# A change to a kernel

A Trainium2 kernel in Tile for eight cores. Each change is traced through the code before it is run; then its result is given, and at the end why.

## The inputs

From the reference program:

~~~python
kernel_name = 'mk_cond_resid_d1_seqx_r4_586c96'
~~~

The reference program's inputs, by name, type and shape, before any split over the cores:

~~~text
x: bfloat16 [128, 64, 1024]
cond_512: bfloat16 [128, 128]
L0_cond_weights: bfloat16 [4, 64, 64, 3]
L0_cond_biases: bfloat16 [4, 64]
L0_cond_mod_w: bfloat16 [4, 64, 128]
L0_cond_mod_b: bfloat16 [4, 64]
~~~

## The kernel

This version passes the check below.

~~~python
from concourse import mybir
import concourse.bass as bass
from concourse.libnrt import ArmIdentity
from concourse.kernels.custom_comms.operand import get_peer_info
from concourse.masks import make_identity
ET = mybir.EngineType
AF = mybir.ActivationFunctionType
OP = mybir.AluOpType
BF = mybir.dt.bfloat16
F32 = mybir.dt.float32
CHIP = [list(range(8))]
NPAIR = 8
NB = 2 * NPAIR
def input_shard_spec():
    return {"x": (("core_a", "core_b", "hbm"), None, None), "cond_512": (("core_a", "core_b", "hbm"), None)}
def kernel(tc, ins, outs):
    nc = tc.nc
    x, cond = ins["x"], ins["cond_512"]
    wts, bia, mw, mb = ins["L0_cond_weights"], ins["L0_cond_biases"], ins["L0_cond_mod_w"], ins["L0_cond_mod_b"]
    out = outs[0]
    mm = nc.tensor.matmul
    V, A, P = nc.vector, nc.scalar, nc.gpsimd
    xv = x[:, :, :].rearrange("(j s) c l -> (s c) j l", s=2)
    ov = out[:, :, :].rearrange("(k j s) c l -> s j c k l", k=8, s=2)
    pa = {ArmIdentity(k, n=128).logical: ArmIdentity(k, n=128).pa for k in range(128)}
    LO, HI = slice(0, 64), slice(64, 128)
    HALF = (LO, HI)
    with tc.sbuf_pool(name="cst", bufs=1) as cst, tc.sbuf_pool(name="wk", bufs=4) as wk, \
            tc.psum_pool(name="ps", bufs=1) as ps, \
            tc.manual_schedule(engines={ET.PE, ET.Activation, ET.DVE, ET.Pool}):
        BUFS = {"l1": 2, "h": 1, "lt": 1, "z": 2, "m": 2}
        def psum(tag):
            return ps.tile([128, 512], F32, name="ps_" + tag, tag=tag, bufs=BUFS[tag])
        def sb(shape, name, dt=BF):
            return cst.tile(shape, dt, name=name)
        WN = sb([128, 2, 192], "WN")
        CN = sb([16, 128], "CN")
        MW = sb([128, 2, 128], "MW")
        MBI = sb([4, 2, 64], "MBI")
        X = sb([128, NPAIR, 1024], "X")
        wsrc = wts[:, :, :, :].rearrange("(m a) o i k -> (a o) m (i k)", a=2)
        nc.sync.dma_start(out=MW[:], in_=mw[:, :, :].rearrange("(a l) i s -> (l i) a s", l=2))
        nc.sync.dma_start(out=CN[:], in_=cond[:, :])
        nc.sync.dma_start(out=WN[:], in_=wsrc)
        nc.sync.dma_start(out=MBI[:, 0, :], in_=mb[:, :])
        nc.sync.dma_start(out=MBI[:, 1, :], in_=bia[:, :])
        nc.sync.dma_start(out=X[:, 0, :], in_=xv[:, 0, :])
        nc.sync.dma_start(out=X[:, 1, :], in_=xv[:, 1, :])
        nc.sync.dma_start(out=X[:, 2:5, :], in_=xv[:, 2:5, :])
        nc.sync.dma_start(out=X[:, 5:8, :], in_=xv[:, 5:8, :])
        WNv = WN[:, :, :].rearrange("p l (i k) -> p l k i", k=3)
        def wt(l, k):
            return WNv[HALF[l % 2], l // 2, k, :]
        WZ = sb([128, 512], "WZ")
        EPS = sb([128, 1], "EPS", F32)
        DUM = sb([128, 1], "DUM", F32)
        V.memset(EPS[:], 576e-8)
        V.memset(WZ[:], 0.0)
        A.activation(DUM[:], EPS[:], AF.Sqrt)
        pwarm = psum("z")
        def filler(dst, n, cols=512):
            for _ in range(n):
                mm(dst[:, 0:cols], WZ[:, 0:128], WZ[:, 0:cols], start=True, stop=True)
        filler(pwarm, 4)
        filler(pwarm, 1, 96)
        I1 = sb([128, 128], "I1")
        make_identity(nc, I1[:])
        I2 = sb([128, 64], "I2")
        ISS = sb([128, 3, 64], "ISS")
        P1B = sb([128, 5, 64], "P1B")
        P2 = sb([128, 3, 64], "P2")
        P3O = sb([128, 4, 64], "P3O")
        G4 = sb([128, 4, 64], "G4")
        P3F = sb([128, 6, 64], "P3F")
        K2N = sb([64, 6, 64], "K2N")
        HSB = [sb([128, 6, 64], f"HS{q}") for q in range(3)]
        XBS = sb([128, NPAIR, 2, 10], "XBS")
        Y1B = sb([64, NPAIR, 2, 2, 8], "Y1B")
        Y2B = sb([128, NPAIR, 2, 2, 8], "Y2B")
        Y3B = sb([128, NPAIR, 2, 2, 10], "Y3B")
        for t in (P1B, G4, *HSB):
            V.memset(t[:], 0.0)
        for t in (XBS, Y1B, Y2B, Y3B, P3F):
            P.memset(t[:], 0.0)
        V.tensor_tensor(I2[:], I1[:, 0:64], I1[:, 64:128], OP.add)
        for q, v in enumerate((.25, .75, .25)):
            V.tensor_scalar(ISS[:, q, :], I2[:], v, None, OP.mult)
        def fir(dst, l, order, k, h):
            w = HALF[l % 2]
            q, c = (((0, 0), (1, 1), (1, 0)), ((0, 1), (0, 0), (1, 1)))[order[h]][k]
            mm(dst[HALF[h], q * 64:q * 64 + 128], wt(l, k), ISS[w, c:c + 2, :].rearrange("p q o -> p (q o)"),
               start=(k == 0), stop=(k == 2), skip_group_check=True)
        S = sb([128, 4, 16], "S", F32)
        S2 = sb([128, 4, 16], "S2")
        E1 = sb([128, 16], "E1", F32)
        E2 = sb([128, 16], "E2", F32)
        E3 = sb([128, 16], "E3", F32)
        B2 = sb([128, 16], "B2")
        Q2 = sb([128, 16], "Q2")
        BN = sb([128, 4, 16], "BN")
        S1P = sb([128, NPAIR], "S1P", F32)
        D4P = sb([128, NPAIR], "D4P", F32)
        NR = sb([128, 4, 16], "NR", F32)
        D = sb([128, 4, 16], "D", F32)
        MT = sb([128, 272], "MT")
        SQ = sb([128, 2, 192], "SQ")
        WS = sb([128, 2, 64], "WS")
        BC = sb([128, 4], "BC", F32)
        S2T = sb([128, 16], "S2T")
        WS2 = sb([64, 64], "WS2")
        NR2 = sb([128, 1], "NR2", F32)
        BN0 = sb([128, 16], "BN0", F32)
        SQv = SQ[:, :, :].rearrange("p l (i k) -> p l k i", k=3)
        pt = psum("z")
        mm(pt[:, 0:128], MW[:, 0, :], I1[:], start=True, stop=True)
        mm(pt[:, 128:256], MW[:, 1, :], I1[:], start=True, stop=True)
        mm(pt[:, 256:272], CN[:], I1[0:16, 0:16], start=True, stop=True)
        A.activation(MT[:], pt[:, 0:272], AF.Copy)
        V.tensor_tensor(SQ[:, 1, :], WN[:, 1, :], WN[:, 1, :], OP.mult)
        A.activation(SQ[:, 0, :], WN[:, 0, :], AF.Square)
        fill = psum("l1")
        filler(fill, 1)
        filler(fill, 1, 128)
        psS = psum("m")
        for h in range(2):
            mm(psS[HALF[h], 0:64], MBI[:, 0, :], I1[0:4, 0:4].unsqueeze(2).broadcast_to([4, 4, 16]), start=True, stop=False, skip_group_check=True)
        for l in (2, 0, 1, 3):
            for h in range(2):
                mm(psS[HALF[h], l * 16:l * 16 + 16], MT[:, l * 64:l * 64 + 64], MT[:, 256:272], start=False, stop=(l == 3), skip_group_check=True)
        pbi = psum("z")
        for h in range(2):
            mm(pbi[HALF[h], 0:4], MBI[:, 1, :], I1[0:4, 0:4], start=True, stop=True)
        V.tensor_copy(S[:, :, :].rearrange("p l b -> p (l b)"), psS[:, 0:64])
        A.activation(S2T[:], S[:, 2, :], AF.Square)
        V.tensor_copy(BC[:], pbi[:, 0:4])
        for s in range(2):
            P.tensor_copy(S1P[HALF[s], :], S[HALF[s], 0, s::2])
        P.tensor_tensor(E2[:], S[:, 1, :], S[:, 2, :], OP.mult)
        P.tensor_scalar(B2[:], S[:, 2, :], BC[:, 1:2], 2.0, OP.mult, OP.mult)
        pq, pg = psum("m"), psum("lt")
        p0, p3o = psum("l1"), psum("h")
        kp = ((0, 1), (None, 0), (2, None), (1, 2))
        def raw0(k, h):
            mm(p0[HALF[h], k * 64:k * 64 + 64], wt(0, k), I2[LO, :], start=True, stop=True)
        def raw2(q, h):
            k = kp[q][h]
            mm(p3o[HALF[h], q * 64:q * 64 + 64], wt(2, k or 0), (WZ[LO, 0:64] if k is None else I2[LO, :]), start=True, stop=True)
        def pow2(dst, l, k):
            mm(dst, SQv[HALF[l % 2], l // 2, k, :], I2[HALF[l % 2], :], start=(k == 0), stop=(k == 2))
        pw2 = psum("z")
        for k in range(3):
            fir(pq, 1, (0, 1), k, 0)
            raw2(k, 1)
            fir(pq, 1, (0, 1), k, 1)
            pow2(pw2[LO, 0:64], 2, k)
        A.activation(WS2[:], pw2[LO, 0:64], AF.Copy)
        pw = psum("z")
        raw2(3, 1)
        for q in range(4):
            raw2(q, 0)
            if q < 3:
                pow2(pw[HI, 0:64], 1, q)
        for k in range(3):
            pow2(pw[LO, 0:64], 0, k)
            pow2(pw[HI, 64:128], 3, k)
        A.activation(P3O[:, :, :].rearrange("p k o -> p (k o)"), p3o[:, 0:256], AF.Copy)
        for k in range(3):
            pow2(pw[LO, 64:128], 2, k)
        A.activation(WS[:, :, :].rearrange("p l o -> p (l o)"), pw[:, 0:128], AF.Copy)
        for k in range(3):
            raw0(k, 0)
            fir(pg, 3, (1, 0), k, 0)
            raw0(k, 1)
            fir(pg, 3, (1, 0), k, 1)
        A20 = wk.tile([128, 3, 64], BF, name="A2")
        V.tensor_scalar(A20[:, :, :].rearrange("p k o -> p (k o)"), pq[:, 0:192], S[:, 1, 0:1], S[:, 2, 0:1], OP.mult, OP.mult)
        V.tensor_tensor(S2[:], S[:], S[:], OP.mult)
        V.tensor_copy(P1B[:, 1:4, :].rearrange("p k o -> p (k o)"), p0[:, 0:192])
        psD2 = psum("z")
        for h in range(2):
            mm(psD2[HALF[h], 0:1], WS2[:], S2T[LO, 0:1], start=True, stop=True)
        A.activation(NR2[:], psD2[:, 0:1], AF.Sqrt, bias=EPS[:])
        psD = psum("m")
        def stage_w1(j):
            P1S = wk.tile([128, 5, 64], BF, name="P1S")
            V.tensor_scalar(P1S[:, :, :].rearrange("p k o -> p (k o)"), P1B[:, :, :].rearrange("p k o -> p (k o)"), S1P[:, j:j + 1], None, OP.mult)
            return P1S
        def stage_l1(j, P1S, pl=None, segs=((0, 511),)):
            pl = pl or [psum("l1"), psum("l1")]
            for lo, n in segs:
                for d in range(4):
                    for s in range(2):
                        mm(pl[s][:, lo:lo + n], P1S[HALF[s], d:d + 2, :].rearrange("p k o -> p (k o)"), X[HALF[s], j, d + 2 * lo:d + 2 * lo + 2 * n - 1:2],
                           start=(d == 0), stop=(d == 3), skip_group_check=True)
            return pl
        def stage_a2(b, eng=V):
            A2 = wk.tile([128, 3, 64], BF, name="A2")
            a, p = A2[:, :, :].rearrange("p k o -> p (k o)"), P2[:, :, :].rearrange("p k o -> p (k o)")
            if eng is A:
                A.activation(a, p, AF.Copy, scale=E2[:, b:b + 1])
            else:
                eng.tensor_scalar(a, p, E2[:, b:b + 1], None, OP.mult)
            return A2
        def stage_h(b, A2):
            ph = psum("h")
            a = A2[:, :, :].rearrange("p k o -> p (k o)")
            mm(ph[:, 0:192], P3O[:, 2:4, :].rearrange("p k o -> p (k o)"), a, start=True, stop=False, skip_group_check=True)
            mm(ph[:, 64:256], P3O[:, 0:2, :].rearrange("p k o -> p (k o)"), a, start=False, stop=True, skip_group_check=True)
            return ph
        def stage_hs(b, ph):
            A.activation(HSB[b % 3][:, 1:5, :].rearrange("p k o -> p (k o)"), ph[:, 0:256], AF.Copy, scale=E3[:, b:b + 1])
        def stage_c(b):
            pc = psum("lt")
            g = G4[:, :, :].rearrange("p k o -> p (k o)")
            for q in range(5):
                mm(pc[:, q * 64:q * 64 + 256], HSB[b % 3][:, 4 - q:6 - q, :].rearrange("p k o -> p (k o)"), g, start=(q == 0), stop=(q == 4), skip_group_check=True)
            return pc
        def stage_lt(b, pc, split=False):
            LT = wk.tile([128, 8, 64], BF, name="LT")
            lt = LT[:, :, :].rearrange("p k o -> p (k o)")
            if split:
                for q in range(2):
                    A.activation(lt[:, q * 256:q * 256 + 256], pc[:, q * 256:q * 256 + 256], AF.Copy, scale=E1[:, b:b + 1])
            else:
                A.activation(lt, pc[:], AF.Copy, scale=E1[:, b:b + 1])
            return LT
        def stage_y(b, pl):
            Y1 = wk.tile([128, 512], BF, name="Y1")
            A.activation(Y1[:, 0:511], pl[b % 2][:, 0:511], AF.Identity, bias=BN0[:, b:b + 1])
            return Y1
        def stage_xz(j):
            XZ = wk.tile([128, 1024], BF, name="XZ")
            V.tensor_scalar(XZ[:, 4:1020], X[:, j, 4:1020], BZ[:, j:j + 1], None, OP.add)
            return XZ
        def stage_z(b, LT, Y1, XZ):
            j, s = divmod(b, 2)
            r = HALF[s]
            pz = psum("z")
            for e in range(4):
                mm(pz[:, 0:508], LT[:, 2 * e:2 * e + 2, :].rearrange("p k o -> p (k o)"), Y1[:, e:e + 508], start=(e == 0), stop=(e == 3))
            for par, rr in ((1, LO), (0, HI)):
                c = slice(4 + par, 1019 + par, 2)
                V.scalar_tensor_tensor(O[r, j, c], pz[rr, 0:508], D4P[r, j:j + 1], XZ[r, c], OP.mult, OP.add)
        O = sb([128, NPAIR, 1024], "O")
        OE = sb([64, 520], "OE")
        BZ = sb([128, NPAIR], "BZ", F32)
        def boundary(j0, j1, eng=V):
            n = j1 - j0
            b0, b1 = 2 * j0, 2 * j1
            jj = slice(j0, j1)
            sp = S1P[:, jj].unsqueeze(2).broadcast_to([128, n, 8])
            eng.tensor_tensor(XBS[:, jj, 0, 2:10], X[:, jj, 0:8], sp, OP.mult)
            eng.tensor_tensor(XBS[:, jj, 1, 0:8], X[:, jj, 1016:1024], sp, OP.mult)
            yield
            for s in range(2):
                p1 = psum("m" if s == 0 or j0 else "h")
                r = HALF[s]
                w = n * 16
                pv = p1[0:64, 0:w].rearrange("p (j a k) -> p j a k", j=n, a=2)
                for k in range(3):
                    for a in range(2):
                        mm(pv[:, :, a, :], P1B[r, k + 1, :], XBS[r, jj, a, k:k + 8], start=(k == 0 and a == 0), stop=False, skip_group_check=True)
                mm(p1[0:64, 0:w], I1[r, s * 64:s * 64 + 64], BN[r, 0, b0 + s:b1:2].unsqueeze(2).broadcast_to([64, n, 16]),
                   start=False, stop=True, skip_group_check=True)
                V.tensor_tensor(Y1B[:, jj, s, :, :].rearrange("p j a k -> p j (a k)")[:, :, 1:15], p1[0:64, 0:w].rearrange("p (j c) -> p j c", j=n)[:, :, 1:15],
                                E1[0:64, b0 + s:b1:2].unsqueeze(2).broadcast_to([64, n, 14]), OP.mult)
            yield
            p2 = psum("m")
            w = n * 24
            y1 = Y1B[:, jj, :, :, :].rearrange("p j s a k -> p (j s a) k")
            for d, t in ((0, 4), (1, 2), (2, 0)):
                mm(p2[:, 0:w], K2N[:, t:t + 2, :].rearrange("p k o -> p (k o)"), y1[:, :, d:d + 6], start=(d == 0), stop=(d == 2))
            bb = slice(b0, b1)
            Y2T = wk.tile([128, 2 * n, 12], BF, name=f"Y2T{j0}")
            V.tensor_tensor(Y2T[:], p2[:, 0:w].rearrange("p (b c) -> p b c", b=2 * n), E2[:, bb].unsqueeze(2).broadcast_to([128, 2 * n, 12]), OP.mult)
            y2 = Y2B[:, jj, :, :, :].rearrange("p j s a k -> p (j s) a k")
            V.tensor_tensor(y2[:, :, :, 1:7], Y2T[:, :, :].rearrange("p b (a k) -> p b a k", a=2), B2M[:, bb], OP.add)
            yield
            p3 = psum("m")
            y2m = Y2B[:, jj, :, :, :].rearrange("p j s a k -> p (j s a) k")
            for d in range(3):
                mm(p3[:, 0:w], P3F[:, 2 * d:2 * d + 2, :].rearrange("p k o -> p (k o)"), y2m[:, :, d:d + 6], start=(d == 0), stop=False)
            mm(p3[:, 0:w], I1[:], BN[:, 2, bb].unsqueeze(2).broadcast_to([128, 2 * n, 12]), start=False, stop=True)
            p3v = p3[:, 0:w].rearrange("p (b a k) -> p b a k", b=2 * n, a=2)
            y3 = Y3B[:, jj, :, :, :].rearrange("p j s a k -> p (j s) a k")
            for h in range(2):
                r = HALF[h]
                V.tensor_tensor(y3[r, :, :, 2 - h:8 - h], p3v[r], E3[r, bb].unsqueeze(2).unsqueeze(3).broadcast_to([64, 2 * n, 2, 6]), OP.mult)
            yield
            p4 = psum("m")
            p4v = p4[:, 0:n * 8].rearrange("p (j a k) -> p j a k", j=n, a=2)
            for s in range(2):
                r = HALF[s]
                for a, q in ((0, 0), (1, 2)):
                    for m in range(4):
                        mm(p4v[r, :, a, :], G4[:, m, :], Y3B[:, jj, s, a, q + m:q + m + 4], start=(m == 0 and a == 0), stop=False, skip_group_check=True)
                mm(p4[r, 0:n * 8], I1[:, 0:64], BN[:, 3, b0 + s:b1:2].unsqueeze(2).broadcast_to([128, n, 8]), start=False, stop=True, skip_group_check=True)
            ZB = wk.tile([128, n, 8], F32, name=f"ZB{j0}")
            V.tensor_tensor(ZB[:], p4[:, 0:n * 8].rearrange("p (j k) -> p j k", j=n), D4P[:, jj].unsqueeze(2).broadcast_to([128, n, 8]), OP.mult)
            if j0 == 0:
                V.tensor_tensor(OE[:, 0:4], ZB[LO, 0, 0:4], X[LO, 0, 0:4], OP.add)
                V.tensor_tensor(OE[:, 516:520], ZB[LO, 0, 4:8], X[LO, 0, 1020:1024], OP.add)
            V.tensor_tensor(O[:, jj, 0:4], ZB[:, :, 0:4], X[:, jj, 0:4], OP.add)
            V.tensor_tensor(O[:, jj, 1020:1024], ZB[:, :, 4:8], X[:, jj, 1020:1024], OP.add)
        a2s, w1s, xz, ys, lts, pls = {}, {}, {}, {}, {}, {}
        early, late = boundary(0, 2, P), boundary(2, NPAIR)
        w1s[0] = stage_w1(0)
        ph = stage_h(0, A20)
        pls[0] = [psum("l1"), psum("l1")]
        for l in range(4):
            for h in range(2):
                mm((psD2, psD)[l % 2][HALF[h], l * 16 + 16:l * 16 + 32], WS[HALF[l % 2], l // 2, :], S2[HALF[l % 2], l, :], start=True, stop=True)
        for q, t in enumerate((psD2, psD)):
            A.activation(NR[:, q::2, :], t[:, 16:80].rearrange("p (l b) -> p l b", l=4)[:, q::2, :], AF.Sqrt, bias=EPS[:])
        A.activation(G4[LO, 1:4, :].rearrange("p k o -> p (k o)"), pg[LO, 0:192], AF.Copy, scale=.5)
        A.activation(G4[HI, 0:3, :].rearrange("p k o -> p (k o)"), pg[HI, 0:192], AF.Copy, scale=.5)
        P.tensor_scalar(BN0[:], NR[:, 0, :], BC[:, 0:1], None, OP.mult)
        P.tensor_tensor(BN[:], NR[:], BC[:].unsqueeze(2).broadcast_to([128, 4, 16]), OP.mult)
        D0 = sb([128, 1], "D0", F32)
        V.reciprocal(D0[:], NR2[:])
        V.tensor_scalar(HSB[0][:, 1:5, :].rearrange("p k o -> p (k o)"), ph[:, 0:256], S[:, 3, 0:1], D0[:], OP.mult, OP.mult)
        next(early)
        P.tensor_scalar(Q2[:], S[:, 2, :], BC[:, 1:2], 0.25, OP.mult, OP.mult)
        B2M = sb([128, 16, 2, 6], "B2M")
        P.tensor_copy(B2M[:], B2[:].unsqueeze(2).unsqueeze(3).broadcast_to([128, 16, 2, 6]))
        P.tensor_tensor(B2M[LO, :, 0, 0], B2[LO, :], Q2[LO, :], OP.subtract)
        P.tensor_tensor(B2M[HI, :, 1, 5], B2[HI, :], Q2[HI, :], OP.subtract)
        stage_l1(0, w1s[0], pls[0], segs=((127, 259),))
        A.activation(P2[:, :, :].rearrange("p k o -> p (k o)"), pq[:, 0:192], AF.Copy)
        a2s[1] = stage_a2(1, A)
        ys[0] = wk.tile([128, 512], BF, name="Y1")
        A.activation(ys[0][:, 127:386], pls[0][0][:, 127:386], AF.Identity, bias=BN0[:, 0:1])
        V.reciprocal(D[:, :, :].rearrange("p l b -> p (l b)"), NR[:, :, :].rearrange("p l b -> p (l b)"))
        V.tensor_tensor(E1[:], D[:, 0, :], D[:, 1, :], OP.mult)
        V.tensor_tensor(E3[:], D[:, 2, :], S[:, 3, :], OP.mult)
        for s in range(2):
            V.tensor_copy(D4P[HALF[s], :], D[HALF[s], 3, s::2])
        pb = psum("m")
        for d in range(2):
            mm(pb[:, 0:16], P3O[:, 2 * d:2 * d + 2, :].rearrange("p k o -> p (k o)"), B2[:], start=(d == 0), stop=False)
        mm(pb[:, 0:16], I1[:], BN[:, 2, :], start=False, stop=True)
        Y3I = sb([128, 16], "Y3I")
        V.tensor_tensor(Y3I[:], pb[:, 0:16], E3[:], OP.mult)
        lts[0] = stage_lt(0, stage_c(0), split=True)
        pb2 = psum("m")
        for s in range(2):
            for m in range(4):
                mm(pb2[HALF[s], 0:8], G4[:, m, :], Y3I[:, s::2], start=(m == 0), stop=False)
            mm(pb2[HALF[s], 0:8], I1[:, 0:64], BN[:, 3, s::2], start=False, stop=True)
        w1s[1] = stage_w1(1)
        V.tensor_tensor(BZ[:], pb2[:, 0:8], D4P[:], OP.mult)
        XZ0 = sb([128, 1600], "XZ0")
        V.tensor_scalar(XZ0[:, 260:764], X[:, 0, 260:764], BZ[:, 0:1], None, OP.add)
        xz[0] = XZ0
        def zmm(dst, lo, n):
            for e in range(4):
                mm(dst, lts[0][:, 2 * e:2 * e + 2, :].rearrange("p k o -> p (k o)"), ys[0][:, e + lo:e + lo + n], start=(e == 0), stop=(e == 3))
        def ends(t):
            return t[:, 0:512].rearrange("p (a q) -> p a q", a=4)[:, ::3, 0:127]
        pz = psum("z")
        zmm(pz[:, 0:252], 128, 252)
        stage_l1(0, w1s[0], pls[0], segs=((0, 127), (386, 125)))
        hp = stage_h(1, a2s[1])
        for par, rr in ((1, LO), (0, HI)):
            c = slice(260 + par, 763 + par, 2)
            V.scalar_tensor_tensor(O[LO, 0, c], pz[rr, 0:252], D4P[LO, 0:1], XZ0[LO, c], OP.mult, OP.add)
        pf = psum("z")
        for n, (t, q) in enumerate(((0, 0), (3, 0), (1, 1), (2, 1))):
            mm(pf[HI, t * 64:t * 64 + 192], ISS[HI, q, :], WNv[HI, 0, :, :], start=(n == 0), stop=(n == 3), skip_group_check=True)
            if n < 3:
                mm(pf[LO, n * 64:n * 64 + 64], wt(2, n), I2[LO, :], start=True, stop=True)
        next(early)
        A.activation(ends(ys[0]), ends(pls[0][0]), AF.Identity, bias=BN0[:, 0:1])
        stage_hs(1, hp)
        A.activation(K2N[:, :, :].rearrange("p k o -> p (k o)"), pf[HI, 0:384], AF.Copy)
        A.activation(P3F[LO, 2:5, :].rearrange("p k o -> p (k o)"), pf[LO, 0:192], AF.Copy)
        A.activation(P3F[HI, 1:4, :].rearrange("p k o -> p (k o)"), pf[LO, 0:192], AF.Copy)
        V.tensor_scalar(XZ0[:, 4:260], X[:, 0, 4:260], BZ[:, 0:1], None, OP.add)
        V.tensor_scalar(XZ0[:, 764:1020], X[:, 0, 764:1020], BZ[:, 0:1], None, OP.add)
        a2s[2] = stage_a2(2)
        next(early)
        pz = psum("z")
        zmm(pz[:, 0:128], 0, 128)
        zmm(pz[:, 128:256], 380, 128)
        pc = stage_c(1)
        ys[1] = stage_y(1, pls[0])
        next(early)
        for par, rr in ((1, LO), (0, HI)):
            V.scalar_tensor_tensor(OE[:, 4 + par:516 + par].rearrange("p (a q) -> p a q", a=2)[:, :, 0:256:2],
                                   pz[rr, 0:256].rearrange("p (a q) -> p a q", a=2), D4P[LO, 0:1],
                                   XZ0[LO, 4 + par:1524 + par].rearrange("p (a q) -> p a q", a=2)[:, :, 0:256:2], OP.mult, OP.add)
        lts[1] = stage_lt(1, pc)
        stage_hs(2, stage_h(2, a2s[2]))
        pls[1] = stage_l1(1, w1s[1])
        next(early, None)
        a2s[3] = stage_a2(3)
        ys[2], ys[3] = stage_y(2, pls[1]), None
        for b in range(1, NB):
            j = b // 2
            if b > 1:
                next(late, None)
            if b + 1 < NB:
                lts[b + 1] = stage_lt(b + 1, stage_c(b + 1))
            stage_z(b, lts[b], ys[b], xz[j])
            if b == 1:
                ys[3] = stage_y(3, pls[1])
            if b + 2 < NB:
                stage_hs(b + 2, stage_h(b + 2, a2s[b + 2]))
            if b + 3 < NB:
                a2s[b + 3] = stage_a2(b + 3)
            if b % 2 == 0 and j + 1 < NPAIR:
                pls[j + 1] = stage_l1(j + 1, w1s[j + 1])
                ys[b + 2], ys[b + 3] = stage_y(b + 2, pls[j + 1]), stage_y(b + 3, pls[j + 1])
            if b % 2 == 1 and j + 1 < NPAIR:
                xz[j + 1] = stage_xz(j + 1)
                if j + 2 < NPAIR:
                    w1s[j + 2] = stage_w1(j + 2)
            next(late, None)
        R = sb([128, NPAIR, 7, 1024], "R")
        RE = sb([64, 7, 520], "RE")
        chunks = [(LO, 0)] + [(HALF[s], j) for j in range(NPAIR - 1) for s in range(2)] + [(slice(0, 128), NPAIR - 1)]
        MID, EA, EB = slice(260, 764), slice(0, 260), slice(764, 1024)
        with tc.collective(replica_groups=CHIP, shared_outs=[R[:], RE[:]], sems=len(chunks)) as cc:
            for arm in tc.SwitchCoreId([ET.Pool, ET.SP], n=128):
                rank = arm.logical % 8
                base = arm.logical - rank
                if rank != 0:
                    p = get_peer_info(arm.pa, pa[base])
                    def send(dst, src, n):
                        cc.remote_dma(dst, src, remote_sem=cc.sems[n], pid=p.peer_pid, routing_id=p.peer_routing_id, dma_engine_mask=p.peer_dma_mask)
                    for n, (r, j) in enumerate(chunks):
                        if n == 0:
                            send(R[LO, 0, rank - 1, MID], O[LO, 0, MID], 0)
                        elif n == 1:
                            send(RE[:, rank - 1, :], OE[:], 1)
                        else:
                            send(R[r, j, rank - 1, :], O[r, j, :], n)
                else:
                    cc.wait_entry_barrier(synchronizes=[R[:], RE[:]])
                    inc = sum(bin(get_peer_info(pa[base + q], arm.pa).peer_dma_mask).count("1") for q in range(1, 8))
                    st = nc.sync.dma_start
                    for n, (r, j) in enumerate(chunks):
                        if n == 0:
                            st(out=ov[0, 0, :, 0, MID], in_=O[LO, 0, MID])
                            cc.wait_inc(cc.sems[n], inc, acquire=[R[LO, 0, :, MID]])
                            st(out=ov[0, 0, :, 1:8, MID], in_=R[LO, 0, :, MID])
                        elif n == 1:
                            for c, e in ((EA, slice(0, 260)), (EB, slice(260, 520))):
                                st(out=ov[0, 0, :, 0, c], in_=OE[:, e])
                            cc.wait_inc(cc.sems[n], inc, acquire=[RE[:]])
                            for c, e in ((EA, slice(0, 260)), (EB, slice(260, 520))):
                                st(out=ov[0, 0, :, 1:8, c], in_=RE[:, :, e])
                        else:
                            halves = [s for s in range(2) if r in (HALF[s], slice(0, 128))]
                            for s in halves:
                                st(out=ov[s, j, :, 0, :], in_=O[HALF[s], j, :])
                            cc.wait_inc(cc.sems[n], inc, acquire=[R[r, j, :, :]])
                            for s in halves:
                                st(out=ov[s, j, :, 1:8, :], in_=R[HALF[s], j, :, :])
~~~

## The check

Each version is built for the chip and then run in the instruction-level simulator with its race detector on. The run must end, and the outputs must be finite and agree with the reference within bounds. A version can fail by a data race, a semaphore race, a deadlock, NaN or inf, wrong values, a read of memory that it has not written, or a refusal by the build. The simulator fills memory that was never written with NaN and refuses most reads of bytes that still belong to an earlier tile. Tile gives a tile its slot at its first write; tiles of one tag take their slots in the order in which the code first writes them, while other ready work may be reordered; a deadlock over slots is found when the kernel is built. The race detector takes semaphore waits and drains, with what follows from them, as order. Queue order serves between TensorE's matmuls and transposes, except in the row-tile case below; on another engine it does not order a compute instruction's write after an earlier compute instruction's read, whatever the distance. It also counts as data races, when nothing orders them, two engines on one PSUM bank and 32-partition quadrant, reads included; two matmuls from different row tiles of one tiling mode into one bank and quadrant; and two Pool instructions in which different Q7 cores both read or both write the same 16 partitions, the cores being counted from each operand's start partition. A wait on an engine's compute instruction covers its earlier compute instructions. Most reads of SBUF or PSUM bytes last written under another tensor's name are refused, padding included.

## Change 1, to the kernel above

~~~diff
--- before.py
+++ after.py
@@ -107,7 +107,6 @@
         WS = sb([128, 2, 64], "WS")
         BC = sb([128, 4], "BC", F32)
         S2T = sb([128, 16], "S2T")
-        WS2 = sb([64, 64], "WS2")
         NR2 = sb([128, 1], "NR2", F32)
         BN0 = sb([128, 16], "BN0", F32)
         SQv = SQ[:, :, :].rearrange("p l (i k) -> p l k i", k=3)
@@ -127,16 +126,11 @@
         for l in (2, 0, 1, 3):
             for h in range(2):
                 mm(psS[HALF[h], l * 16:l * 16 + 16], MT[:, l * 64:l * 64 + 64], MT[:, 256:272], start=False, stop=(l == 3), skip_group_check=True)
-        pbi = psum("z")
-        for h in range(2):
-            mm(pbi[HALF[h], 0:4], MBI[:, 1, :], I1[0:4, 0:4], start=True, stop=True)
         V.tensor_copy(S[:, :, :].rearrange("p l b -> p (l b)"), psS[:, 0:64])
         A.activation(S2T[:], S[:, 2, :], AF.Square)
-        V.tensor_copy(BC[:], pbi[:, 0:4])
-        for s in range(2):
-            P.tensor_copy(S1P[HALF[s], :], S[HALF[s], 0, s::2])
+        for t in range(2):
+            P.tensor_copy(S1P[HALF[t], :], S[HALF[t], 0, t::2])
         P.tensor_tensor(E2[:], S[:, 1, :], S[:, 2, :], OP.mult)
-        P.tensor_scalar(B2[:], S[:, 2, :], BC[:, 1:2], 2.0, OP.mult, OP.mult)
         pq, pg = psum("m"), psum("lt")
         p0, p3o = psum("l1"), psum("h")
         kp = ((0, 1), (None, 0), (2, None), (1, 2))
@@ -147,40 +141,37 @@
             mm(p3o[HALF[h], q * 64:q * 64 + 64], wt(2, k or 0), (WZ[LO, 0:64] if k is None else I2[LO, :]), start=True, stop=True)
         def pow2(dst, l, k):
             mm(dst, SQv[HALF[l % 2], l // 2, k, :], I2[HALF[l % 2], :], start=(k == 0), stop=(k == 2))
-        pw2 = psum("z")
+        pw2, pw = psum("z"), psum("z")
         for k in range(3):
             fir(pq, 1, (0, 1), k, 0)
             raw2(k, 1)
             fir(pq, 1, (0, 1), k, 1)
             pow2(pw2[LO, 0:64], 2, k)
-        A.activation(WS2[:], pw2[LO, 0:64], AF.Copy)
-        pw = psum("z")
         raw2(3, 1)
         for q in range(4):
             raw2(q, 0)
             if q < 3:
                 pow2(pw[HI, 0:64], 1, q)
         for k in range(3):
+            raw0(k, 1)
             pow2(pw[LO, 0:64], 0, k)
             pow2(pw[HI, 64:128], 3, k)
-        A.activation(P3O[:, :, :].rearrange("p k o -> p (k o)"), p3o[:, 0:256], AF.Copy)
-        for k in range(3):
-            pow2(pw[LO, 64:128], 2, k)
-        A.activation(WS[:, :, :].rearrange("p l o -> p (l o)"), pw[:, 0:128], AF.Copy)
         for k in range(3):
             raw0(k, 0)
-            fir(pg, 3, (1, 0), k, 0)
-            raw0(k, 1)
-            fir(pg, 3, (1, 0), k, 1)
+        A.activation(WS[LO, 1, :], pw2[LO, 0:64], AF.Copy)
+        A.activation(P3O[:, :, :].rearrange("p k o -> p (k o)"), p3o[:, 0:256], AF.Copy)
+        A.activation(WS[:, 0, :], pw[:, 0:64], AF.Copy)
+        A.activation(WS[HI, 1, :], pw[HI, 64:128], AF.Copy)
+        filler(fill, 1, 256)
         A20 = wk.tile([128, 3, 64], BF, name="A2")
         V.tensor_scalar(A20[:, :, :].rearrange("p k o -> p (k o)"), pq[:, 0:192], S[:, 1, 0:1], S[:, 2, 0:1], OP.mult, OP.mult)
         V.tensor_tensor(S2[:], S[:], S[:], OP.mult)
         V.tensor_copy(P1B[:, 1:4, :].rearrange("p k o -> p (k o)"), p0[:, 0:192])
         psD2 = psum("z")
         for h in range(2):
-            mm(psD2[HALF[h], 0:1], WS2[:], S2T[LO, 0:1], start=True, stop=True)
+            mm(psD2[HALF[h], 0:1], WS[LO, 1, :], S2T[LO, 0:1], start=True, stop=True)
         A.activation(NR2[:], psD2[:, 0:1], AF.Sqrt, bias=EPS[:])
-        psD = psum("m")
+        filler(fill, 1, 320)
         def stage_w1(j):
             P1S = wk.tile([128, 5, 64], BF, name="P1S")
             V.tensor_scalar(P1S[:, :, :].rearrange("p k o -> p (k o)"), P1B[:, :, :].rearrange("p k o -> p (k o)"), S1P[:, j:j + 1], None, OP.mult)
@@ -306,20 +297,31 @@
         early, late = boundary(0, 2, P), boundary(2, NPAIR)
         w1s[0] = stage_w1(0)
         ph = stage_h(0, A20)
-        pls[0] = [psum("l1"), psum("l1")]
-        for l in range(4):
+        psD = psum("m")
+        def demod(ls):
+            for l in ls:
+                for h in range(2):
+                    mm(psD[HALF[h], l * 16:l * 16 + 16], WS[HALF[l % 2], l // 2, :], S2[HALF[l % 2], l, :], start=True, stop=True)
+        demod((0, 2))
+        filler(fill, 1, 64)
+        demod((1, 3))
+        A.activation(NR[:, :, :].rearrange("p l b -> p (l b)"), psD[:, 0:64], AF.Sqrt, bias=EPS[:])
+        for h in range(2):
+            mm(fill[HALF[h], 0:4], MBI[:, 1, :], I1[0:4, 0:4], start=True, stop=True)
+        for k in range(3):
             for h in range(2):
-                mm((psD2, psD)[l % 2][HALF[h], l * 16 + 16:l * 16 + 32], WS[HALF[l % 2], l // 2, :], S2[HALF[l % 2], l, :], start=True, stop=True)
-        for q, t in enumerate((psD2, psD)):
-            A.activation(NR[:, q::2, :], t[:, 16:80].rearrange("p (l b) -> p l b", l=4)[:, q::2, :], AF.Sqrt, bias=EPS[:])
+                fir(pg, 3, (1, 0), k, h)
+        D0 = sb([128, 1], "D0", F32)
+        V.reciprocal(D0[:], NR2[:])
+        V.tensor_copy(BC[:], fill[:, 0:4])
         A.activation(G4[LO, 1:4, :].rearrange("p k o -> p (k o)"), pg[LO, 0:192], AF.Copy, scale=.5)
         A.activation(G4[HI, 0:3, :].rearrange("p k o -> p (k o)"), pg[HI, 0:192], AF.Copy, scale=.5)
+        pls[0] = [psum("l1"), psum("l1")]
         P.tensor_scalar(BN0[:], NR[:, 0, :], BC[:, 0:1], None, OP.mult)
         P.tensor_tensor(BN[:], NR[:], BC[:].unsqueeze(2).broadcast_to([128, 4, 16]), OP.mult)
-        D0 = sb([128, 1], "D0", F32)
-        V.reciprocal(D0[:], NR2[:])
         V.tensor_scalar(HSB[0][:, 1:5, :].rearrange("p k o -> p (k o)"), ph[:, 0:256], S[:, 3, 0:1], D0[:], OP.mult, OP.mult)
         next(early)
+        P.tensor_scalar(B2[:], S[:, 2, :], BC[:, 1:2], 2.0, OP.mult, OP.mult)
         P.tensor_scalar(Q2[:], S[:, 2, :], BC[:, 1:2], 0.25, OP.mult, OP.mult)
         B2M = sb([128, 16, 2, 6], "B2M")
         P.tensor_copy(B2M[:], B2[:].unsqueeze(2).unsqueeze(3).broadcast_to([128, 16, 2, 6]))
@@ -335,13 +337,14 @@
         V.tensor_tensor(E3[:], D[:, 2, :], S[:, 3, :], OP.mult)
         for s in range(2):
             V.tensor_copy(D4P[HALF[s], :], D[HALF[s], 3, s::2])
+        lts[0] = stage_lt(0, stage_c(0), split=True)
         pb = psum("m")
         for d in range(2):
             mm(pb[:, 0:16], P3O[:, 2 * d:2 * d + 2, :].rearrange("p k o -> p (k o)"), B2[:], start=(d == 0), stop=False)
         mm(pb[:, 0:16], I1[:], BN[:, 2, :], start=False, stop=True)
         Y3I = sb([128, 16], "Y3I")
         V.tensor_tensor(Y3I[:], pb[:, 0:16], E3[:], OP.mult)
-        lts[0] = stage_lt(0, stage_c(0), split=True)
+        stage_l1(0, w1s[0], pls[0], segs=((0, 127), (386, 125)))
         pb2 = psum("m")
         for s in range(2):
             for m in range(4):
@@ -359,7 +362,6 @@
             return t[:, 0:512].rearrange("p (a q) -> p a q", a=4)[:, ::3, 0:127]
         pz = psum("z")
         zmm(pz[:, 0:252], 128, 252)
-        stage_l1(0, w1s[0], pls[0], segs=((0, 127), (386, 125)))
         hp = stage_h(1, a2s[1])
         for par, rr in ((1, LO), (0, HI)):
             c = slice(260 + par, 763 + par, 2)
~~~

### Trace

1. The hunks, in order.
- (a) `WS2` is deleted.
- (b) `pbi` (tag z) and its `BC` copy go, the S1P loop variable becomes `t`, and the early `B2` goes.
- (c) `pw2, pw` (z) are made together. The `P3O`/`WS` copies move behind the raw and pow2 matmuls, l=2 is computed once, and `fir(pg,...)` leaves. `psD2` (z) takes `WS[LO, 1, :]`, and two fillers write `fill` (l1).
- (d) `psD` (m) is now one tile for all four layers, through `demod` with a filler in the middle. One Sqrt writes `NR`, the bias transpose goes to `fill[.., 0:4]`, and `fir(pg)`, `D0` and `BC` follow. `pls[0]` is made later.
- (e) `B2` moves behind `next(early)`.
- (f) `stage_c(0)`/`stage_lt(0)` move ahead of `pb`.
- (g) The outer `stage_l1` segments move ahead of `pb2`.

2. `WS2`: is any reader left? Its only uses were the Copy and the `psD2` matmul, and both are replaced. `WS[LO, 1, :]` is written by `A.activation(WS[LO, 1, :], pw2[LO, 0:64], AF.Copy)`, ahead of `mm(psD2[HALF[h], 0:1], WS[LO, 1, :], S2T[LO, 0:1])`. Both operands are on partitions 0 to 63.

3. Is `WS` complete for `demod`? It reads `WS[HALF[l % 2], l // 2, :]`.
- l=0 is [LO,0] and l=1 is [HI,0], both from `pw[:, 0:64]`. The LO part is written by `pow2(pw[LO, 0:64], 0, k)`, the HI part by `pow2(pw[HI, 0:64], 1, q)`, q=0..2.
- l=2 is [LO,1], from `pw2`. l=3 is [HI,1], from `pw[HI, 64:128]`.
- `pw[LO, 64:128]` is now unwritten, and nothing reads it, since the copies are split.

The start flag of l=3 clears bits on the HI quadrants only, after the l=1 group has closed at q=2. The l=0 group on LO keeps its bits.

4. Row tiles in `pw`/`pw2`: LO outputs come from LO rows and HI outputs from HI rows, so no quadrant sees two row tiles. `p0` and `p3o` take LO rows only (`wt(0,..)`, `wt(2,..)`). `pq` and `pg` take HI rows only. The new interleaving of `raw0(k, 1)` with pow2 touches different banks.

5. Tag z: first writes run pwarm, pt, pw2, pw, psD2, pz. Two slots.
- pw2 takes pwarm's slot. pw needs pt's, freed by the `MT` copy.
- psD2 needs pw2's or pw's, freed by the `WS` copies. Those wait only for matmuls ahead of psD2 on the PE.
- The first pz needs pw's slot or psD2's, freed by the NR2 read. All are earlier in program order.

6. Tag l1 is the tightest: `fill` now lives until `V.tensor_copy(BC[:], fill[:, 0:4])`. `p0` holds the other slot until the `P1B` copy. The next tiles are the two of `pls[0]`, first written in `stage_l1(0, ..., segs=((127, 259),))`. Could the PE wait there on the VectorE while the VectorE waits on a later matmul?
- VectorE up to BC runs A20 (pq), S2, P1B (p0), P1S, D0 (NR2), BC (fill).
- Each source is produced ahead of that stage_l1, so there is no cycle.
- `w1s[0]` needs S1P, which depends only on S.

7. Tag m: psS, pq, psD, pb, pb2, then the boundary tiles. psD takes psS's slot (freed by the S copy). pq is held until `A.activation(P2...)`. pb takes psD's slot after the NR Sqrt, and pb2 takes pq's after P2. Both reads are earlier on ScalarE than `stage_lt(0)`, and neither needs pb.

Tag h: p3o is freed by P3O ahead of `stage_h(0, A20)`. Tag lt: pg is freed by the two G4 copies ahead of `stage_c(0)`. These close.

8. The new `psD` layout: the Sqrt reads `psD[:, 0:64]` as l*16+b, and the matmuls write `l * 16:l * 16 + 16` on both halves, so all 64 columns on 128 partitions are written. Each matmul has start and stop, so a cleared bit harms nothing.

9. Row tiles in `psD`: `WS[HALF[l % 2], ...]` means l=0,2 run from rows 0 to 63 and l=1,3 from rows 64 to 127, both onto LO and HI partitions of one bank. The former code put even l in psD2 and odd l in psD. Is this a collision of two row tiles of one mode?
- Issue order is demod((0, 2)), `filler(fill, 1, 64)`, demod((1, 3)).
- The filler is `mm(dst, WZ[:, 0:128], WZ[:, 0:64])`: K=128, M=128, so it occupies every row group and column group.
- The Trainium skill's TensorE page says that concurrency arises between distinct row groups, and that matmuls start and end in program order.
- The filler shares row groups with the even layers before it and with the odd layers after it. It is therefore not "across row tiles" with either, and queue order serves on both sides. The chain is LO matmul, filler, HI matmul.
- Within each demod call the row tile is constant.

This closes provided the detector follows order through the filler. That is the one point where the printed text leaves some doubt.

10. `fill` as bias target: `mm(fill[HALF[h], 0:4], MBI[:, 1, :], I1[0:4, 0:4])` has K=4, after a K=128 filler into the same bank. The tiling modes differ and the row groups overlap, so queue order serves. The columns are overwritten with start=True on both halves. The copy to BC reads only 0:4, and no filler writes `fill` after it. No other engine reads that bank.

11. `BC` and `B2`: the readers are BN0, BN, B2 and Q2 on Pool, all written after the BC copy. B2 now follows `next(early)`, whose first segment reads X, S1P and writes XBS, never B2. B2M, the subtracts and pb come after B2. The moved Pool op covers 128 partitions from 0, so its cores match those of Q2 and E2. The HI subtract reads B2 with other cores, but that is a write-then-read dependency that Tile waits for. `P` touches no PSUM here.

12. Does the renamed `t` disturb anything? It is a plain loop variable; the functions that use `s` or `t` bind their own.

13. `D0`: allocated and reciprocated ahead of the HSB[0] scalar op; NR2 comes from the earlier Sqrt. NR is wholly written before BN0, BN and `V.reciprocal(D...)`.

14. `pg`: with k outer and h inner, each half starts at k=0. For h=0 the column blocks are q=0,0,1, and for h=1 q=0,1,1. Columns 128 to 191 are first touched with clear bits and overwrite. The result equals the former interleaving. G4 reads follow k=2.

15. The moved `stage_l1` segments (0,127) and (386,125) write both `pls[0]` banks. The ScalarE read of `pls[0][0][:, 127:386]` comes earlier in program order, so Tile makes the PE wait for it. ScalarE does that read after BN0 and before `stage_lt(0)`, with no need of the segments. Each start clears bits, not data, and the 127..385 group is finished. The two banks take one row tile each. `ends` reads 0..126 and 384..510: 384 and 385 come from the middle segment and the rest from these two.

16. `stage_lt(0, stage_c(0))` ahead of pb: it needs HSB[0], G4 and E1. E1 is issued on the VectorE ahead of Y3I, so ScalarE's wait does not depend on pb. pb itself needs P3O, B2 and BN, all earlier.

17. Weighing: slots, writers and values all close. The riskiest new access is the shared `psD` bank fed by both row tiles, closed by `filler(fill, 1, 64)` between the halves, which spans the whole array. The forecast is a pass, with a row-tile data race on psD as the remaining alternative.

Verdict before the run: it passes the check (chance of passing: 77 in 100).

### Result

The version failed with a data race.

~~~text
concourse.bass_interp.WorkerRaceCondition: Worker process crashed during simulation: 1 (exit code 1), 2 (exit code 1), 3 (exit code 1), 4 (exit code 1), 5 (exit code 1), 6 (exit code 1), 7 (exit code 1), 8 (exit code 1)
Worker 1 raised bass_rust.PsumBankConflict: PSUM bank conflict (core 0): PE WRITE(ps_m_270) and the earlier PE WRITE(ps_m_270) both use PSUM bank 4, partitions 0-31, and nothing orders them: the earlier instruction is PE instruction #122 and engine PE is only synchronized with PE instructions through #98. PSUM collision: two Tensor Engine matmuls from different row tiles (stationary operands at SBUF partitions 0 and 64, tiling mode 64x64) write the same PSUM bank quadrant (partitions 0-63 and 0-63) without ordering. The PE array runs different row tiles of one tiling mode concurrently; on trn2 [cut]
Prior Instruction I-273 :  PE Matmult out=[dt.float32@ps_m_270_set+32:[[512, 64], [1, 16]]] in=[dt.bfloat16@S2_166_set+32:[[64, 64], [1, 16]], dt.bfloat16@WS_179_set+64:[[128, 64], [1, 64]]] start_tensor_calc=True stop_tensor_calc=True tile_size=(64, 64) tile_position=(0, 0) ldweights=False  layer=timed_kernel
Current Instruction I-276 :  PE Matmult out=[dt.float32@ps_m_270_set+16:[[512, 64], [1, 16]]] in=[dt.bfloat16@S2_166_set+4112:[[64, 64], [1, 16]], dt.bfloat16@WS_179_set+8192:[[128, 64], [1, 64]]] start_tensor_calc=True stop_tensor_calc=True tile_size=(64, 64) tile_position=(64, 0) ldweights=False  layer=timed_kernel
Prior Instruction Traceback:
File "kernel.py", line 305, in kernel
demod((0, 2))
File "kernel.py", line 304, in demod
mm(psD[HALF[h], l * 16:l * 16 + 16], WS[HALF[l % 2], l // 2, :], S2[HALF[l % 2], l, :], start=True, stop=True)
~~~

## Trying a fix

Step 9 already found this hazard but dismissed it. I-273 is `demod((0, 2))` with l=2, h=0: position (0, 0), output +32. I-276 is l=1, h=0: position (64, 0), output +16. Both are 64x64 tiles writing bank 4. The full-array filler adds no synchronization: PE is synchronized only through #98, while I-273 is #122. Each row tile needs its own bank.

~~~diff
--- before.py
+++ after.py
@@ -302,9 +302,10 @@
             for l in ls:
                 for h in range(2):
-                    mm(psD[HALF[h], l * 16:l * 16 + 16], WS[HALF[l % 2], l // 2, :], S2[HALF[l % 2], l, :], start=True, stop=True)
+                    mm((psD2, psD)[l % 2][HALF[h], l * 16 + 16:l * 16 + 32], WS[HALF[l % 2], l // 2, :], S2[HALF[l % 2], l, :], start=True, stop=True)
         demod((0, 2))
         filler(fill, 1, 64)
         demod((1, 3))
-        A.activation(NR[:, :, :].rearrange("p l b -> p (l b)"), psD[:, 0:64], AF.Sqrt, bias=EPS[:])
+        for q, t in enumerate((psD2, psD)):
+            A.activation(NR[:, q::2, :], t[:, 16:80].rearrange("p (l b) -> p l b", l=4)[:, q::2, :], AF.Sqrt, bias=EPS[:])
         for h in range(2):
             mm(fill[HALF[h], 0:4], MBI[:, 1, :], I1[0:4, 0:4], start=True, stop=True)
~~~

Even layers join `psD2`, whose first matmuls also use rows 0 to 63; odd layers alone use `psD`. No new PSUM tile is needed. `psD2` lives until its Sqrt, while the first `pz` can take the slot of `pw`, so tag z closes. Each Sqrt reads only written columns, and Tile orders the even writes after the NR2 read. The remaining risk is a second fault hidden later, perhaps around `fill` or the moved stages; a pass is more likely. Chance of passing: 86 in 100.

The patched version passed the check.

The run confirms that splitting even and odd layers over `psD2` and `psD` removes the race; the patched version was not run on a chip. This cures the fault, but gives up the shared `psD` tile and single Sqrt. "Each row tile needs its own bank" is too strong: a semaphore wait between the halves also counts as order. For the detector, the filler left between the `demod` calls did not order the two row tiles.

## Why change 1 failed

The rule comes from the check's text: queue order serves between TensorE's matmuls and transposes, except for two matmuls from different row tiles of one tiling mode into one bank and quadrant, where semaphore waits and drains, with what follows from them, are the order. `filler(fill, 1, 64)` is neither. Before the change these lines were protected by `(psD2, psD)[l % 2]`, which gave each row tile its own bank.

For the chip, the Trainium skill's PSUM page records error 1004 for such writes at four or more fp32 columns per matmul; each of these writes 16. Whether a full-array matmul between them keeps them apart was not run on a chip.

The trace in hindsight. Step 9 reached the right bank, layers and halves, and even recalled that the former code split even and odd l. It then closed the question with "queue order serves on both sides. The chain is LO matmul, filler, HI matmul." That assumed that two queue-order links through a third matmul add up to an order between the row tiles. A quick look at the body of `filler`, `mm(dst[:, 0:cols], WZ[:, 0:128], WZ[:, 0:cols], ...)`, shows a plain matmul into `fill`, with no wait that joins the two halves.

The step used the TensorE page's in-order start and end of matmuls, yet the PSUM page leaves synchronization between row tiles to software. Step 17 repeated the filler as the closing line, so it falls as well; its named alternative was the actual fault. The patched version keeps the filler and passes because the two row tiles no longer share a bank.

To carry over. When a change gathers matmuls from different row tiles of one tiling mode (here stationary operands that start at partitions 0 and 64) into one PSUM bank and quadrant, look for a semaphore wait or drain, or what follows from one, that orders them. A full-array matmul placed between them does not count as order for this checker.
